# A change to a kernel

A Trainium2 kernel in raw Bass. Each change is traced through the code before it is run; then its result is given, and at the end why.

## The kernel

This version passes the check below. Parts that the changes do not touch are left out, as marked.

~~~python
from contextlib import ExitStack
import numpy as np
import concourse.bass as bass
from concourse import mybir
F32 = mybir.dt.float32
F32R = mybir.dt.float32r
BF16 = mybir.dt.bfloat16
I32 = mybir.dt.int32
U32 = mybir.dt.uint32
ALU = mybir.AluOpType
ACT = mybir.ActivationFunctionType
AX = mybir.AxisListType
P = 128
D = 512
KD = D // P
# ... lines 16 to 32 left out
    def __init__(self, filled, freed, items, before=0):
        assert items % len(filled) == 0 and before % len(filled) == 0
        self.before = before // len(filled)
# ... lines 36 to 49 left out
    def sem(name):
        taken.append(nc.alloc_semaphore(prefix + name))
        return taken[-1]
# ... lines 53 to 67 left out
        eng.scalar_tensor_tensor(out=y, in0=a, scalar=1.5, in1=y, op0=ALU.add, op1=ALU.mult).then_inc(sem, c.inc())
def layer_norm_scales(eng, sem, c, x, st, w, out, tiles=slice(0, NT)):
# ... lines 70 to 78 left out
    eng.scalar_tensor_tensor(out=w[1], in0=w[1], scalar=0.25, in1=w[1],
                             op0=ALU.mult, op1=ALU.mult).then_inc(sem, c.inc())
    eng.wait_ge(sem, c.now)
    eng.scalar_tensor_tensor(out=w[0], in0=w[0], scalar=1.0 / D, in1=w[1],
# ... lines 83 to 88 left out
    eng.scalar_tensor_tensor(out=out[:, :, 1], in0=w[2], scalar=-0.5, in1=w[3],
                             op0=ALU.mult, op1=ALU.mult).then_inc(sem, c.inc())
# ... lines 91 to 95 left out
        sem = semaphores(nc, ctx, "su_")
# ... lines 97 to 113 left out
def split_weights(nc, name, parts, raw, sync, vector, gpsimd, scalar=None):
    with ExitStack() as ctx:
        sem = semaphores(nc, ctx, name)
# ... lines 117 to 132 left out
        def _(eng):
            for i in range(len(parts)):
                _, hi, _, r = views(i)
                eng.wait_ge(loaded[i % 2], 16 * (i // 2 + 1))
                eng.activation(hi, r, ACT.Copy).then_inc(hi_done, 1)
# ... lines 138 to 158 left out
    sb = lambda name, shape, dt=F32: ctx.enter_context(nc.sbuf_tensor(name, shape, dt))
# ... lines 160 to 163 left out
    sem = semaphores(nc, ctx, "rt_")
# ... lines 165 to 185 left out
        eng.scalar_tensor_tensor(out=A, in0=U, scalar=-HI, in1=A, op0=ALU.mult, op1=ALU.add).then_inc(vdone, c.inc())
        eng.wait_ge(vdone, c.now)
        eng.scalar_tensor_tensor(out=A, in0=U, scalar=-LO, in1=A, op0=ALU.mult, op1=ALU.add).then_inc(vdone, c.inc())
        eng.wait_ge(vdone, c.now)
        PI = 3.1415925
        eng.tensor_scalar(A, A, PI, -PI, ALU.min, ALU.max).then_inc(vdone, c.inc())
        assert c.now == angles_ready
    def tables(eng):
        eng.wait_ge(sdone, 1)
        cs = CS[:, :, :, :].rearrange("p t c (a i) -> p t c a i", i=2)
        both = lambda k: sn[:, k].rearrange("p t c h -> p t (c h)")
        for i in range(2):
            eng.tensor_copy(cs[:, :, 0, :, i], both(1)).then_inc(vdone, c.inc())
            eng.tensor_scalar(cs[:, :, 1, :, i], both(0), -1.0 if i == 0 else 1.0, None,
                              ALU.mult).then_inc(vdone, c.inc())
        eng.wait_ge(vdone, c.now)
    def sines(eng):
        eng.wait_ge(vdone, angles_ready)
        eng.activation(sn[:, :, :, :, :].rearrange("p a t c h -> p (a t c h)"),
                       ang[:, :, :, :, :].rearrange("p a t c h -> p (a t c h)"), ACT.Sin).then_inc(sdone, 1)
    return load, angles, sines, tables
def rope_attention(nc, core, ctx_d, pos, Wq, Wkv, Wout, bout, gate, add_column, columns_added):
    H, HD = 32, 16
    R = 2 * HD
    PAIRS = H // 2
    HALF = PAIRS // 2
    QUADS = H // 4
    LEAD = 2
    OH = 8
    NO = H // OH
    SLOTS = OH // 2
    NP_, NPT = 4, 10
    NW_ = 3
    VW = 3 * HD
    SCALE = 1.0 / HD ** 0.5
    END = B * PAIRS
    ITEMS_AT = {-15: ("X0",), -14: (("Q0", 0, 2),), -13: (("Q0", 2, 4), "C"), -12: ("X1", "K0"), -11: (("Q1", 0, 1),),
                -10: (("Q1", 1, 3),), -9: (("Q1", 3, 4), ("K1", 0, 1)), -8: (("K1", 1, 2), "q0a"), -7: ("k0ha",),
                -6: ("k0la", "V0"), -5: ("q1a", "V1"), -4: ("k1ha", "k1la"), -2: ("q0b",), -1: ("q1b",), 0: ("k0hb",),
                1: ("k0lb",), 2: ("k1hb",), 4: ("k1lb",), 28: (("O0", 0, 1),), 29: (("O0", 1, 2),), 30: (("O0", 2, 4),),
                31: (("O1", 0, 2),), 32: (("O1", 2, 4),)}
    LAST_AT = {19: ("O0",), 20: ("O1",)}
    TERMS = {"Q": KD, "K": KC, "V": KC, "O": KD}
# ... lines 229 to 237 stand in the diff
        for b in range(B):
            at = s - PAIRS * b
            named = ITEMS_AT.get(at, ()) if b < B - 1 or at < PAIRS else LAST_AT.get(at, ())
            for n in named:
                n, i, j = (n, 0, TERMS.get(n[0], 1)) if isinstance(n, str) else n
                found.append((0 if i else 1 if n[0] in "qk" else 2, b, n, i, j))
        return [f[1:] for f in sorted(found, key=lambda f: f[0])]
    def items(s):
        return [(b, n) for b, n, i, j in pieces(s) if j == TERMS.get(n[0], 1)]
    def due(s, table):
        return [(b, table[s - PAIRS * b]) for b in range(B) if s - PAIRS * b in table]
    number = {}
    for s_ in range(FIRST, LAST):
        for b_, n_, i_, j_ in pieces(s_):
            if i_ == 0:
                number[b_, n_] = len(number)
    with ExitStack() as ctx:
        sb = lambda name, shape, dt=F32: ctx.enter_context(nc.sbuf_tensor("a_" + name, shape, dt))
        sem = semaphores(nc, ctx, "a_")
        wq, wkv, wo = sb("wq", [P, KD, D]), sb("wkv", [P, KC, 2 * D]), sb("wo", [P, KD, D])
        CS = sb("cs", [P, NT, 2, 2 * 8])
        lnsc, st, llw = sb("lnsc", [P, NT, 2]), sb("st", [P, NT, 6]), sb("llw", [P, 5, NT])
        brow, blow, bias = sb("brow", [1, D]), sb("blow", [1, D], F32R), sb("bias", [2, D], F32R)
        one, ones = sb("one", [2, P]), sb("ones", [2, P], F32R)
        ctxb = sb("ctx", [P, BT, CD])
        xn = sb("xn", [P, BT, D])
        xT, cT = sb("xT", [P, KD, S]), sb("cT", [P, KC, S])
        rot, tmp = sb("rot", [P, 2, D]), sb("tmp", [P, 2, D])
        hlq, hlk = sb("hlq", [P, 2, H, 2, HD]), sb("hlk", [P, 2, 2, H, 2, HD])
        qT, khT, klT = [sb(n, [P, QUADS, S], F32R) for n in ("qT", "khT", "klT")]
        V = [sb(f"V{i}", [P, BT, PAIRS * VW]) for i in range(2)]
        nm = sb("nm", [P, 4, 2, BT])
        den, rec = sb("den", [P, H, BT]), sb("rec", [P, H, BT])
        Pr = sb("P", [P, NP_, BT, S])
        PT = sb("PT", [P, NPT, BT, S])
        recw, recT = sb("recw", [P, 2, BT, OH, HD]), sb("recT", [P, 2, S])
        aT = [sb(f"aT{i}", [P, NO, S]) for i in range(2)]
        W = [ctx.enter_context(nc.psum_tensor(f"a_W{i}", [P, 512], F32)) for i in range(NW_)]
        SC = [ctx.enter_context(nc.psum_tensor(f"a_SC{i}", [P, 512], F32)) for i in range(2)]
        T_ = [ctx.enter_context(nc.psum_tensor(f"a_T{i}", [P, 512], F32)) for i in range(2)]
        O = ctx.enter_context(nc.psum_tensor("a_O", [P, 512], F32))
        wq_in, wkv_in, wo_in, row_in, bias_set, bias_in = [
            sem(n) for n in ("wq_in", "wkv_in", "wo_in", "row_in", "bias_set", "bias_in")]
# ... lines 281 to 348 left out
        def _(eng):
# ... lines 350 to 371 left out
            for s in range(FIRST, LAST):
                for b, n in due(s, ROTATE_AT):
# ... lines 374 to 383 left out
        def _(eng):
# ... lines 385 to 452 left out
            for s in range(FIRST, LAST):
# ... lines 454 to 463 left out
                for b, n in due(s, ROTATE_AT):
# ... lines 465 to 467 left out
                for b, n in due(s, LOW_AT):
# ... lines 469 to 473 left out
        def _(eng):
# ... lines 475 to 483 left out
            def turned_back(g):
                eng.wait_ge(turned[1], g + 1)
                until_weighted(eng, g)
                eng.activation(PT[:, (2 * g + 1) % NPT, :, :].rearrange("p t s -> p (t s)"), T_[1][:, :],
                               ACT.Copy).then_inc(pt_done[1], 1)
            def turned_denominators(n):
                eng.wait_ge(weighted_done, n + 1)
                ge(eng, att_ready, n - 1)
                eng.activation(recT[:, n % 2, :], O[:, S:2 * S], ACT.Copy).then_inc(rec_turned, 1)
            def turned_context(b):
# ... lines 494 to 496 left out
                eng.activation(cT[:, :, :].rearrange("p k (t n) -> p t k n", t=BT),
                               bank((b, "C"))[:, :].rearrange("p (t k n) -> p t k n", t=BT, k=KC),
                               ACT.Copy).then_inc(*freed((b, "C")))
            def turned_tokens_(b, n):
# ... lines 501 to 504 left out
                eng.activation(xT[:, :, t * P:(t + 1) * P], bank((b, n))[:, :].rearrange("p (k n) -> p k n", k=KD),
                               ACT.Copy).then_inc(*freed((b, n)))
            def high_part(b, n):
# ... lines 508 to 510 left out
                eng.activation(part(n, 0).bitcast(F32R), as_part(n, rot[:, n % 2, :]), ACT.Copy).then_inc(hi_done, 1)
            def unit(b, n):
                filled(eng, (b, n))
                until_scored(eng, b, "ab".index(n[-1]))
                eng.activation(unit_target(n), bank((b, n))[:, :].rearrange("p (g n) -> p g n", g=QUADS // 2),
                               ACT.Copy).then_inc(*freed((b, n)))
            def values(b, n):
                filled(eng, (b, n))
                ge(eng, weighted_done, NO * (b - 1))
                eng.activation(V[b % 2][:, int(n[1]), :].rearrange("p (a c e) -> p a c e", c=3, e=HD)[:, :, 0:3:2, :],
                               bank((b, n))[:, :].rearrange("p (a c e) -> p a c e", c=2, e=HD),
                               ACT.Copy).then_inc(*freed((b, n)))
            sines(eng)
            eng.wait_ge(consts, 3)
            for s in range(FIRST, LAST):
# ... lines 526 to 541 left out
                for b, n in due(s, HIGH_AT):
                    high_part(b, n)
        @block.tensor
        def _(eng):
# ... lines 546 to 567 left out
            def item(b, n, i0, i1):
# ... lines 569 to 582 left out
                if n[0] in "KV":
# ... lines 584 to 586 left out
                    product(it, [(cT[:, k, tok(t)], wkv[:, k, i * D:(i + 1) * D]) for k in range(KC)], i0, i1)
# ... lines 588 to 661 left out
def expert_ffn(nc, core, w_gate, wg, wu, wd, sg, su, sd, gate):
    E, K, I = wg.shape[0], 4, wg.shape[2]
# ... lines 664 to 674 left out
    GATE, UP, DOWN = KD * GE, KD * I, J * D
# ... lines 676 to 692 left out
    xn_rows = nc.dram_tensor("b_xn_rows", [T + BLOCK, D], F32, kind="Internal").ap()
    y_rows = nc.dram_tensor("b_y_rows", [T + BLOCK, D], F32, kind="Internal").ap()
    core.xn_rows, core.y_rows = xn_rows, y_rows
    slots = nc.dram_tensor("b_slots", [PADS + BLOCK, 2], F32, kind="Internal").ap()
    with ExitStack() as ctx:
        sb = lambda n, shape, dt=F32: ctx.enter_context(nc.sbuf_tensor("b_" + n, shape, dt))
        sem = semaphores(nc, ctx, "b_")
# ... lines 700 to 703 left out
        xg = sb("xg", [P, RING, D])
# ... lines 705 to 707 left out
        ysb = sb("ysb", [P, RING, D])
        entry = sb("entry", [P, ENT, 2, 2])
        lnsc, st, lw = sb("lnsc", [P, NT, 2]), sb("st", [P, NT, 6]), sb("lw", [P, 5, NT])
        gw = sb("gw", [E, D])
        zero, empty = sb("zero", [P, D]), sb("empty", [P, BLOCK, 2])
# ... lines 713 to 741 left out
        gw_in, gw_turned, gw_ready = sem("gw_in"), sem("gw_turned"), sem("gw_ready")
# ... lines 743 to 764 left out
        def down_rows(w, j, n):
            return w[0:n, GATE + UP + j * D:GATE + UP + (j + 1) * D]
# ... lines 767 to 769 left out
        def _(eng):
            def weights(s, g_, u_, d_):
# ... lines 772 to 776 left out
                eng.dma_start(r[:, GATE + UP:GATE + UP + 2 * D].rearrange("p (j n) -> p j n", j=2),
                              d_[0:2 * P, :].rearrange("(j p) n -> p j n", p=P)).then_inc(raw_in[s % 2], 16)
                eng.dma_start(r[0:TAIL, GATE + UP + 2 * D:RAW], d_[2 * P:I, :]).then_inc(raw_in[s % 2], 16)
# ... lines 780 to 783 left out
            def routed_weights(s):
# ... lines 785 to 788 left out
                whole = lambda w3: w3[bass.ds(e, 1)].rearrange("o (k p) n -> p (o k) n", p=P)
                weights(s, whole(wg), whole(wu), wd[bass.ds(e, 1)].rearrange("o i n -> (o i) n"))
            def entries(r):
# ... lines 792 to 794 left out
                eng.dma_start(entry[:, r % ENT, :, :], slots[bass.ds(at, BLOCK), :]
                              .rearrange("(h p) c -> p h c", p=P)).then_inc(entry_in[r % ENT], 16)
            eng.dma_start(gw[:, :], w_gate).then_inc(gw_in, 16)
# ... lines 798 to 839 left out
        def _(eng):
# ... lines 841 to 860 left out
            def send_entries(g):
                eng.wait_ge(ent_ready, g + 1)
                for t in range(GT * g, GT * g + GT):
                    for k in range(K):
                        eng.indirect_dma_start(
                            out=slots, out_offset=bass.IndirectOffsetOnAxis(ap=at_u[:, t, k:k + 1], axis=0),
                            in_=ent[:, t, k, :], in_offset=None).then_inc(ent_sent, 16)
            def gather(v):
# ... lines 869 to 872 left out
                eng.indirect_dma_start(
                    out=xg[:, v % RING, :], out_offset=None, in_=xn_rows,
                    in_offset=bass.IndirectOffsetOnAxis(ap=entry[:, r % ENT, h, 1:2].bitcast(U32), axis=0)
                ).then_inc(x_got[v % RING], 16)
            def add_rows(v):
# ... lines 878 to 881 left out
                eng.indirect_dma_start(
                    out=y_rows, out_offset=bass.IndirectOffsetOnAxis(ap=entry[:, r % ENT, h, 1:2].bitcast(U32), axis=0),
# ... lines 884 to 900 left out
        def _(eng):
# ... lines 902 to 978 left out
            eng.wait_ge(gw_in, 16)
            for k in range(KD):
                m = eng.transpose(R[:, k * E:(k + 1) * E], gw[:, k * P:(k + 1) * P], core.ident[0:E, 0:E])
            m.then_inc(gw_turned, 1)
# ... lines 983 to 998 left out
        def _(eng):
            def split_high(s, i):
# ... lines 1001 to 1005 left out
                eng.activation(wh[s % 2][:, cols], raw[s % 2][:, cols], ACT.Copy).then_inc(w_hi, 1)
            def copy_out(v):
# ... lines 1008 to 1012 left out
                eng.activation(ysb[:, v % RING, :], Y[v % 2][:, :], ACT.Copy).then_inc(y_free, 1)
            def tokens_high(v):
                eng.wait_ge(turned, v + 1)
                ge(eng, up_done, v - 1)
                eng.activation(xh[:, v % 2].rearrange("p k n -> p (k n)"), XT[:, :], ACT.Copy).then_inc(x_hi, 1)
            def acts_high(v):
                eng.wait_ge(a_turned, v + 1)
                ge(eng, y_done, v - 1)
                eng.activation(ah[:, v % 2, :], AT[:, 0:J * P], ACT.Copy).then_inc(a_hi, 1)
            def gate_silu(v):
                eng.wait_ge(g_done, v + 1)
                ge(eng, act_done, v - 1)
                if v < NT:
                    eng.activation(lg[:, v, :], G[v % 2][:, I:GE], ACT.Copy)
                eng.activation(silu[:, v % 2, :], G[v % 2][:, 0:I], ACT.Silu).then_inc(silu_done, 1)
            eng.wait_ge(gw_turned, 1)
            eng.wait_ge(raw_in[0], 64)
            eng.activation(raw[0][:, 0:GATE].rearrange("p (k n) -> p k n", k=KD)[:, :, I:GE],
                           R[:, 0:KD * E].rearrange("p (k n) -> p k n", k=KD), ACT.Copy).then_inc(gw_ready, 1)
            eng.wait_ge(gw_ready, 1)
# ... lines 1033 to 1035 left out
            for u in range(-2, NU + 1):
# ... lines 1037 to 1055 left out
                if u == 22:
                    eng.wait_ge(plan_turned, 1)
                    eng.activation(plan_i[:, :, :].rearrange("o a n -> o (a n)"), R[0:1, 0:128],
                                   ACT.Copy).then_inc(plan_known, 1)
# ... lines 1060 to 1227 left out
def normed_attention(nc, core, ctx_d, Wq, bq, Wk, bk, Wv, bv, Wkv_dca, bkv_dca, qn_w, qn_b, kn_w, kn_b,
# ... lines 1229 to 1253 left out
    HIGH_AT = {-10: 0, -9: 1, -8: 2, -7: 3}
    LOW_AT = {-9: 0, -8: 1, -7: 2, -6: 3}
# ... lines 1256 to 1262 left out
    def due(s, table):
        return [(b, table[s - PAIRS * b]) for b in range(B) if s - PAIRS * b in table]
# ... lines 1265 to 1268 left out
    with ExitStack() as ctx:
        sb = lambda name, shape, dt=F32: ctx.enter_context(nc.sbuf_tensor("c_" + name, shape, dt))
        sem = semaphores(nc, ctx, "c_")
        wq, wo = sb("wq", [P, KD, D]), sb("wo", [P, KD, D])
        wkv, wdc = sb("wkv", [P, KC, 2 * D]), sb("wdc", [P, KC, 2 * D])
        lnsc, st, llw = sb("lnsc", [P, NT, 2]), sb("st", [P, NT, 6]), sb("llw", [P, 5, NT])
        mean = sb("mean", [P, KD * H])
        bias = sb("bias", [4, 4, D], F32R)
# ... lines 1277 to 1280 left out
        xn = sb("xn", [P, BT, D])
        xT = sb("xT", [P, KD, S])
        cT, cD = [sb(f"cT{i}", [P, KC, S]) for i in range(2)], [sb(f"cD{i}", [P, KC, P]) for i in range(2)]
        cen, sq = sb("cen", [P, 4, D]), sb("sq", [P, 2, D])
# ... lines 1285 to 1287 left out
        V = [sb(f"V{i}", [P, BT, D]) for i in range(2)]
        nm = sb("nm", [P, 4, 2, BT, 2])
        den, rec, ratio = sb("den", [P, H, BT, 2]), sb("rec", [P, H, BT, 2]), sb("ratio", [P, 2, 2, BT])
        Pr = sb("P", [P, NP_, BT, S])
# ... lines 1292 to 1349 left out
        def _(eng):
# ... lines 1351 to 1361 left out
            pieces = [(0, 1, bq, 0), (0, 1, bo_d, 3), (1, 2, bkv_dca[0:D], 1), (1, 2, bkv_dca[D:2 * D], 2)]
            for r0, r1, src, kind in pieces:
                eng.dma_start(brow[r0:r1, kind, :], src.partition_broadcast(1)).then_inc(rows_in, 16)
            for half, b_ in enumerate((bk, bv)):
                v = b_.rearrange("(h s e) -> s h e", s=2, e=HD)
                cols = slice(half * D // 2, (half + 1) * D // 2)
# ... lines 1368 to 1370 left out
            eng.dma_start(wkv[:, :, 0:D], kview(Wk)).then_inc(wkv_in, 16)
            eng.dma_start(wkv[:, :, D:2 * D], kview(Wv)).then_inc(wkv_in, 16)
# ... lines 1373 to 1456 left out
        def _(eng):
# ... lines 1458 to 1489 left out
            centred(wdc[:, :, 0:D].rearrange("p k (h e) -> p k h e", e=HD), KC, H)
# ... lines 1491 to 1552 left out
            for s in range(FIRST, LAST):
# ... lines 1554 to 1568 left out
                for b, n in due(s, LOW_AT):
# ... lines 1570 to 1576 left out
        def _(eng):
# ... lines 1578 to 1591 left out
            def turned_back(g):
                eng.wait_ge(turned[1], g + 1)
                ge(eng, weighted_done, (g - NPT // 2) // 2 + 1)
                eng.activation(PT[:, (2 * g + 1) % NPT, :, :].rearrange("p t s -> p (t s)"), T[1][:, :],
                               ACT.Copy).then_inc(pt_done[1], 1)
            def turned_denominators(n):
                eng.wait_ge(weighted_done, n + 1)
                ge(eng, att_ready, n - 1)
                eng.activation(recT[:, n % 2, :], O[:, S:2 * S], ACT.Copy).then_inc(rec_turned, 1)
            def turned_context(b):
# ... lines 1602 to 1606 left out
                eng.activation(c_[:, :, 0:P], w[:, 0], ACT.Copy)
                eng.activation(c_[:, :, P:MAIN], w[:, 1, :, 0:MT], ACT.Copy)
                eng.activation(d_[:, :, MT:P], w[:, 1, :, MT:P], ACT.Copy).then_inc(*freed((b, "C")))
            def turned_tokens_(b, n):
# ... lines 1611 to 1614 left out
                eng.activation(xT[:, :, t * P:(t + 1) * P], bank((b, n))[:, :].rearrange("p (k n) -> p k n", k=KD),
                               ACT.Copy).then_inc(*freed((b, n)))
            def deviations(b, n):
# ... lines 1618 to 1620 left out
                eng.activation(cen[:, i, :], bank((b, n))[:, :], ACT.Copy).then_inc(cen_done, 1)
                eng.wait_ge(cen_done, 4 * b + i + 1)
                eng.sem_inc(We[number[b, n] % NW_], 1)
            def high_part(b, n):
# ... lines 1625 to 1628 left out
                eng.activation(part(n, 0).bitcast(F32R), as_part(n, cen[:, n, :]), ACT.Copy).then_inc(hi_done, 1)
            def unit(b, n):
                filled(eng, (b, n))
                until_scored(eng, b, "ab".index(n[-1]))
                eng.activation(unit_target(n), bank((b, n))[:, :].rearrange("p (g n) -> p g n", g=HALF),
                               ACT.Copy).then_inc(*freed((b, n)))
            def values(b, n):
                filled(eng, (b, n))
                ge(eng, weighted_done, NQ * (b - 1))
                eng.activation(V[b % 2][:, int(n[1]), :], bank((b, n))[:, :], ACT.Copy).then_inc(*freed((b, n)))
            eng.wait_ge(consts, 6)
            for s in range(FIRST, LAST):
# ... lines 1641 to 1658 left out
                for b, n in due(s, HIGH_AT):
                    high_part(b, n)
        @block.tensor
        def _(eng):
# ... lines 1663 to 1682 left out
            def item(b, n):
# ... lines 1684 to 1697 left out
                if n[0] in "KV":
# ... lines 1699 to 1702 left out
                    if t:
                        terms += [(cD[b % 2][:, k, :], wdc[:, k, i * D:(i + 1) * D]) for k in range(KC)]
# ... lines 1705 to 1773 left out
def add_column(eng, core, table, scattered, c):
    if c:
        eng.wait_ge(scattered, 16 * c)
    eng.indirect_dma_start(out=table, out_offset=bass.IndirectOffsetOnAxis(ap=core.place_rows[:, c:c + 1], axis=0),
                           in_=core.place_sums[:, c, :], in_offset=None, compute_op=ALU.add).then_inc(scattered, 16)
def scatter_tables(nc, core, x, W, atoms, eaw, importance, mask_idx, table):
    E, A = eaw.shape
    NS = mask_idx.shape[0]
    C = NS // P
    H = D
    NP = 3
    NW = 512
    with ExitStack() as ctx:
        sb = lambda n, shape, dt=F32: ctx.enter_context(nc.sbuf_tensor("st_" + n, shape, dt))
        sem = semaphores(nc, ctx, "st_")
# ... lines 1789 to 1820 left out
        def _(eng):
# ... lines 1822 to 1831 left out
            eng.dma_start(table[H * H:H * H + NS, :].rearrange("(p r) e -> p (r e)", p=P), zeros[:, :]).then_inc(zeroed, 16)
            for k in range(KD):
                eng.wait_ge(wide_ready, k + 1)
                eng.dma_start(table[k * P * H:(k + 1) * P * H, :].rearrange("(p r) e -> p (r e)", p=P),
# ... lines 1836 to 1849 left out
        def _(eng):
# ... lines 1851 to 1853 left out
            eng.activation(eaT[:, :], tb[:, :], ACT.Copy).then_inc(aseq, 1)
            eng.wait_ge(imp_in, 16)
            eng.activation(imp[:, :], imp[:, :], ACT.Sigmoid).then_inc(aseq, 1)
            for k in range(KD):
                eng.wait_ge(w_turned, k + 1)
                eng.activation(wide[:, k], wb[k % 3][:, :].unsqueeze(2).to_broadcast([P, H, E]), ACT.Copy).then_inc(wide_ready, 1)
# ... lines 1860 to 1921 left out
            eng.wait_ge(w_in, 16)
            for k in range(3):
                turn_maps(k)
            eng.wait_ge(atoms_in, 16)
            eng.wait_ge(aseq, 2)
            for i in range(NS // NW):
                if i >= 2:
                    eng.wait_ge(delta_used, i - 1)
                eng.matmul(delta[i % 2][:, :], eaT[:, :], at_[:, i * NW:(i + 1) * NW],
                           start=True, stop=True).then_inc(delta_done, 1)
            eng.wait_ge(wide_ready, 1)
            turn_maps(3)
            eng.wait_ge(eqm_ready, 2)
            eng.wait_ge(consts, 2)
            for a in range(C):
                eng.matmul(dups[:, a:a + 1], eqm[:, a, :], ones[:, :], start=True, stop=True)
            eng.wait_ge(delta_used, NS // NW)
            for a in range(C):
                m = eng.transpose(wT[:, a * E:(a + 1) * E], wgt[:, a::C], core.ident[0:E, 0:E])
            m.then_inc(wT_done, 1)
            eng.wait_ge(parts_ready, 1)
            eng.wait_ge(wide_ready, KD)
            W_ = NP * E
            for a in range(C):
                o = acc[a // HALF][:, (a % HALF) * W_:(a % HALF + 1) * W_]
                m = eng.matmul(o, eq[:, a, :], parts[:, a, :, :].rearrange("p q e -> p (q e)"), start=True, stop=True)
            m.then_inc(summed, 1)
def routed_maps(nc, core, gate_w, table, out):
    E, K = gate_w.shape[0], 2
    BLOCK = P
    NR = (T * K + E * (BLOCK - 1)) // BLOCK
    REGION = T
    PADS = E * REGION
    GT = 4
    NG = NT // GT
    XR, ENT, RING = 4, 6, 4
    AHEAD = 2
    CONSTS = 7
    assert NR <= 64
    def ge(eng, sem, n):
        if n > 0:
            eng.wait_ge(sem, n)
    xn_rows, y_rows = core.xn_rows, core.y_rows
    slots = nc.dram_tensor("d_slots", [PADS + BLOCK, 2], F32, kind="Internal").ap()
# ... lines 1966 to 1972 stand in the diff
        raw, gwT = sb("raw", [E, D]), sb("gwT", [P, KD, E])
        lg, p, ex, rank = sb("lg", [P, NT, E]), sb("p", [P, GT, E]), sb("ex", [P, GT, E]), sb("rank", [P, GT, E])
        m1, s1 = sb("m1", [P, GT]), sb("s1", [P, GT])
        tri = sb("tri", [P, E, E])
        gt, eq = sb("gt", [P, GT, E, E], BF16), sb("eq", [P, GT, E, E], BF16)
        mask = sb("mask", [P, NT, E], BF16)
        earlier, ones = sb("earlier", [P, P], BF16), sb("ones", [P, P], BF16)
        none = sb("none", [P, GT * E], BF16)
        empty = sb("empty", [P, BLOCK, 2])
        region_i, region = sb("region_i", [P, E], I32), sb("region", [P, E])
        expert_i, expert = sb("expert_i", [P, E], I32), sb("expert", [P, E])
        at_step_i, at_step = sb("at_step_i", [P, 1], I32), sb("at_step", [P, 1])
        token = sb("token", [P, NT, K], I32)
        slot, sel = sb("slot", [P, GT, E]), sb("sel", [P, GT, E])
        at_k = sb("at_k", [P, GT, K])
        at_u = sb("at_u", [P, NT, K], U32)
        ent = sb("ent", [P, NT, K, 2])
        nb_i, nb, base, end = (sb("nb_i", [P, E], I32), sb("nb", [P, E]), sb("base", [P, E]), sb("end", [P, E]))
        nb_p, inside, t_e = sb("nb_p", [P, E, E]), sb("inside", [P, 2, E]), sb("t_e", [P, E])
        plan = sb("plan", [P, 4])
        plan_i = sb("plan_i", [1, 2, 64], I32)
        entry = sb("entry", [P, ENT, 2])
        xg, ysb = sb("xg", [P, RING, D]), sb("ysb", [P, RING, D])
        XT = [ctx.enter_context(nc.psum_tensor(f"d_XT{i}", [P, KD * P], F32)) for i in range(2)]
        LG = [ctx.enter_context(nc.psum_tensor(f"d_LG{i}", [P, 512], F32)) for i in range(2)]
        R = ctx.enter_context(nc.psum_tensor("d_R", [P, 512], F32))
# ... lines 1999 to 2005 stand in the diff
            sem(n) for n in ("xn_ready", "turned", "copied", "lg_done", "lg_kept")]
        xn_kept = [sem(f"xn_kept{i}") for i in range(XR)]
        shifted, exped, mask_ready, counted, counts_used = [
            sem(n) for n in ("shifted", "exped", "mask_ready", "counted", "counts_used")]
        ent_ready, ent_sent = sem("ent_ready"), sem("ent_sent")
        plan_ready, plan_turned, plan_known = sem("plan_ready"), sem("plan_turned"), sem("plan_known")
        entry_in, x_got = [sem(f"entry_in{i}") for i in range(ENT)], [sem(f"x_got{i}") for i in range(RING)]
        rows_turned, rows_copied, y_done, y_scaled, y_sent, stored = [
            sem(n) for n in ("rows_turned", "rows_copied", "y_done", "y_scaled", "y_sent", "stored")]
        block = ctx.enter_context(nc.Block())
        @block.sync
        def _(eng):
            def entries(r):
# ... lines 2019 to 2024 stand in the diff
            eng.dma_start(flat, empty[:, :, :].rearrange("p r c -> p (r c)")).then_inc(slots_cleared, 16)
            eng.dma_start(slots[PADS:PADS + BLOCK, :].rearrange("(o r) c -> o (r c)", o=1),
                          empty[0:1, :, :].rearrange("p r c -> p (r c)")).then_inc(slots_cleared, 16)
            for k in range(KD):
                eng.dma_start(y_rows[k * 4 * P:(k + 1) * 4 * P, :].rearrange("(t p) d -> p t d", p=P),
                              core.X[:, 4 * k:4 * k + 4, :]).then_inc(x_kept, 16)
# ... lines 2031 to 2038 stand in the diff
                entries(r)
            eng.wait_ge(y_sent, 16 * NR)
            of = out.rearrange("b s d -> (b s) d")
            for q in range(4):
                rows = slice(q * 4 * P, (q + 1) * 4 * P)
                eng.dma_start(of[rows, :], y_rows[rows, :]).then_inc(stored, 16)
            eng.wait_ge(stored, 64)
        @block.gpsimd
        def _(eng):
            eng.memset(empty[:, :, 0:1], 0.0).then_inc(empty_set, 1)
            eng.iota(empty[:, :, 1:2].bitcast(I32), pattern=[[1, BLOCK], [0, 1]], base=T,
                     channel_multiplier=0).then_inc(empty_set, 1)
            eng.memset(tri[:, :, :], 1.0).then_inc(consts, 1)
            eng.memset(earlier[:, :], 1.0).then_inc(consts, 1)
            eng.memset(ones[:, :], 1.0).then_inc(consts, 1)
            eng.memset(none[:, :], 0.0).then_inc(consts, 1)
            eng.iota(region_i[:, :], pattern=[[REGION, E]], base=0, channel_multiplier=0).then_inc(consts, 1)
            eng.iota(expert_i[:, :], pattern=[[1, E]], base=0, channel_multiplier=0).then_inc(consts, 1)
            eng.iota(at_step_i[:, :], pattern=[[1, 1]], base=0, channel_multiplier=1).then_inc(consts, 1)
            eng.iota(token[:, :, :], pattern=[[P, NT], [0, K]], base=0, channel_multiplier=1).then_inc(consts, 1)
            eng.wait_ge(consts, CONSTS + 1)
            eng.affine_select(out=tri[:, :, :], in_=tri[:, :, :], compare_op=ALU.is_gt, fill=0.0, base=0,
                              pattern=[[1, E], [-1, E]], channel_multiplier=0).then_inc(consts, 1)
            eng.affine_select(out=earlier[:, :], in_=earlier[:, :], compare_op=ALU.is_gt, fill=0.0, base=0,
                              pattern=[[1, P]], channel_multiplier=-1).then_inc(consts, 1)
            def send_entries(g):
                eng.wait_ge(ent_ready, g + 1)
                for t in range(GT * g, GT * g + GT):
                    for k in range(K):
                        eng.indirect_dma_start(
                            out=slots, out_offset=bass.IndirectOffsetOnAxis(ap=at_u[:, t, k:k + 1], axis=0),
                            in_=ent[:, t, k, :], in_offset=None).then_inc(ent_sent, 16)
            def gather(r):
                ge(eng, rows_turned, r - RING + 1)
                eng.wait_ge(entry_in[r % ENT], 16 * (r // ENT + 1))
                eng.indirect_dma_start(
                    out=xg[:, r % RING, :], out_offset=None, in_=xn_rows,
                    in_offset=bass.IndirectOffsetOnAxis(ap=entry[:, r % ENT, 1:2].bitcast(U32), axis=0)
                ).then_inc(x_got[r % RING], 16)
            def add_rows(r):
                eng.wait_ge(y_scaled, r + 1)
                ge(eng, y_sent, 16 * r)
                eng.indirect_dma_start(
                    out=y_rows, out_offset=bass.IndirectOffsetOnAxis(ap=entry[:, r % ENT, 1:2].bitcast(U32), axis=0),
# ... lines 2083 to 2093 left out
                    add_rows(r)
            eng.wait_ge(y_sent, 16 * NR)
        @block.tensor
        def _(eng):
            def turn_tokens(t):
                eng.wait_ge(xn_ready, t + 1)
                ge(eng, copied, t - 1)
                for k in range(KD):
                    m = eng.transpose(XT[t % 2][:, k * P:(k + 1) * P], xn[:, t % XR, k * P:(k + 1) * P], core.ident[:, :])
                m.then_inc(turned, 1)
            def logits(t):
                g = t // GT
                eng.wait_ge(gw_ready, 1)
                eng.wait_ge(copied, t + 1)
                if t % GT == 0:
                    ge(eng, lg_kept, g - 1)
                o = LG[g % 2][:, t % GT * E:(t % GT + 1) * E]
                for k in range(KD):
                    m = eng.matmul(o, xT[:, t % 2, k, :], gwT[:, k, :], start=(k == 0), stop=(k == KD - 1))
                m.then_inc(lg_done, 1)
            def count_chosen(g):
                eng.wait_ge(mask_ready, g + 1)
                ge(eng, counts_used, g)
                eng.matmul(counts, earlier[:, :], mask[:, GT * g:GT * g + GT, :].rearrange("p t e -> p (t e)"),
                           start=True, stop=False)
                for t in range(GT * g + GT - 1):
                    a = max(t + 1 - GT * g, 0)
                    eng.matmul(counts[:, a * E:GT * E].rearrange("p (t e) -> p t e", e=E), ones[:, :],
                               mask[:, t:t + 1, :].to_broadcast([P, GT - a, E]), start=False, stop=False)
                m = eng.matmul(counts, ones[:, :], none[:, :], start=False, stop=True)
                if g == NG - 1:
                    for t in range(NT):
                        m = eng.matmul(totals, ones[:, :], mask[:, t, :], start=(t == 0), stop=(t == NT - 1))
                m.then_inc(counted, 1)
            def turn_rows(r):
                eng.wait_ge(x_got[r % RING], 16 * (r // RING + 1))
                ge(eng, rows_copied, r - 1)
                for k in range(KD):
                    m = eng.transpose(XT[r % 2][:, k * P:(k + 1) * P], xg[:, r % RING, k * P:(k + 1) * P],
                                      core.ident[:, :])
                m.then_inc(rows_turned, 1)
            def maps(r):
                e = eng.value_load(plan_i[0:1, 0, r:r + 1], min_val=0, max_val=E - 1)
                eng.wait_ge(rows_copied, r + 1)
# ... lines 2138 to 2144 stand in the diff
            for k in range(KD):
                m = eng.transpose(R[:, k * E:(k + 1) * E], raw[:, k * P:(k + 1) * P], core.ident[0:E, 0:E])
            m.then_inc(gw_turned, 1)
            for t in range(NT + 8):
                if t < NT:
                    turn_tokens(t)
                if 0 <= t - 1 < NT:
                    logits(t - 1)
                if t >= GT + 3 and t % GT == 3 and t // GT <= NG:
                    count_chosen(t // GT - 1)
            eng.wait_ge(plan_ready, 1)
            for i in range(2):
# ... lines 2157 to 2163 stand in the diff
                    turn_rows(r + 1)
                maps(r)
        @block.scalar
        def _(eng):
            def tokens_copied(t):
                eng.wait_ge(turned, t + 1)
                ge(eng, lg_done, t - 1)
                eng.activation(xT[:, t % 2].rearrange("p k n -> p (k n)"), XT[t % 2][:, :], ACT.Copy).then_inc(copied, 1)
            def logits_kept(g):
                eng.wait_ge(lg_done, GT * (g + 1))
                eng.activation(lg[:, GT * g:GT * g + GT, :].rearrange("p t e -> p (t e)"), LG[g % 2][:, 0:GT * E],
                               ACT.Copy).then_inc(lg_kept, 1)
            def exponentials(g):
                eng.wait_ge(shifted, g + 1)
                eng.activation(ex[:, :, :], ex[:, :, :], ACT.Exp).then_inc(exped, 1)
            def rows_copied_(r):
                eng.wait_ge(rows_turned, r + 1)
                ge(eng, y_done, r - 1)
                eng.activation(xT[:, r % 2].rearrange("p k n -> p (k n)"), XT[r % 2][:, :],
                               ACT.Copy).then_inc(rows_copied, 1)
            eng.wait_ge(gw_turned, 1)
            eng.activation(gwT[:, :, :].rearrange("p k e -> p (k e)"), R[:, 0:KD * E], ACT.Copy).then_inc(gw_ready, 1)
            for t in range(NT + 3):
                if t < NT:
                    tokens_copied(t)
                if t >= GT + 1 and t % GT == 1:
                    logits_kept(t // GT - 1)
                if t >= GT + 2 and t % GT == 2:
# ... lines 2192 to 2197 stand in the diff
        @block.vector
        def _(eng):
            c = Count()
            bc = lambda a: a.unsqueeze(2).to_broadcast([P, GT, E])
            def normed(t):
                if t >= XR:
                    eng.wait_ge(turned, t - XR + 1)
                    eng.wait_ge(xn_kept[t % XR], 16 * (t // XR))
                eng.tensor_scalar(xn[:, t % XR, :], core.X[:, t, :], lnsc[:, t, 0:1], lnsc[:, t, 1:2],
                                  ALU.mult, ALU.add).then_inc(xn_ready, 1)
            def shift_logits(g):
                eng.wait_ge(lg_kept, g + 1)
                eng.wait_ge(vseq, c.now)
                eng.tensor_scalar(p[:, :, :], lg[:, GT * g:GT * g + GT, :], 50.0, -50.0,
                                  ALU.min, ALU.max).then_inc(vseq, c.inc())
                eng.wait_ge(vseq, c.now)
                eng.tensor_reduce(m1[:, :], p[:, :, :], AX.X, ALU.max).then_inc(vseq, c.inc())
                eng.wait_ge(vseq, c.now)
                eng.tensor_tensor(ex[:, :, :], p[:, :, :], bc(m1[:, :]), ALU.subtract).then_inc(shifted, 1)
                eng.wait_ge(consts, CONSTS + 2)
                chosen_part(eng, vseq, c, p[:, :, :], E, tri[:, :, :], gt[:, :, :, :], eq[:, :, :, :])
                eng.wait_ge(vseq, c.now)
                eng.tensor_tensor(gt[:, :, :, :], gt[:, :, :, :], eq[:, :, :, :], ALU.add).then_inc(vseq, c.inc())
                eng.wait_ge(vseq, c.now)
                eng.tensor_reduce(rank[:, :, :], gt[:, :, :, :], AX.X, ALU.add).then_inc(vseq, c.inc())
                eng.wait_ge(vseq, c.now)
                eng.tensor_scalar(mask[:, GT * g:GT * g + GT, :], rank[:, :, :], K - 0.5, None,
                                  ALU.is_lt).then_inc(mask_ready, 1)
            def weights(g):
                eng.wait_ge(exped, g + 1)
                eng.scalar_tensor_tensor(out=p[:, :, :], in0=rank[:, :, :], scalar=K - 0.5, in1=ex[:, :, :],
                                         op0=ALU.is_lt, op1=ALU.mult).then_inc(vseq, c.inc())
                eng.wait_ge(vseq, c.now)
                eng.tensor_reduce(s1[:, :], p[:, :, :], AX.X, ALU.add).then_inc(vseq, c.inc())
                eng.wait_ge(vseq, c.now)
                eng.reciprocal(m1[:, :], s1[:, :]).then_inc(vseq, c.inc())
                eng.wait_ge(vseq, c.now)
                eng.tensor_scalar(m1[:, :], m1[:, :], core.gates[:, 3:4], None, ALU.mult).then_inc(vseq, c.inc())
                eng.wait_ge(vseq, c.now)
                eng.tensor_tensor(p[:, :, :], p[:, :, :], bc(m1[:, :]), ALU.mult).then_inc(vseq, c.inc())
            def places(g):
                tiles = slice(GT * g, GT * g + GT)
                eng.wait_ge(counted, g + 1)
                eng.tensor_tensor(slot[:, :, :], counts.rearrange("p (t e) -> p t e", e=E),
# ... lines 2242 to 2266 left out
                eng.tensor_tensor(nb_p[:, :, :], tri[:, :, :], nb[:, :].unsqueeze(1).to_broadcast([P, E, E]),
                                  ALU.mult).then_inc(vseq, c.inc())
                eng.wait_ge(vseq, c.now)
                eng.tensor_reduce(base[:, :], nb_p[:, :, :], AX.X, ALU.add).then_inc(vseq, c.inc())
                eng.wait_ge(vseq, c.now)
                eng.tensor_tensor(end[:, :], base[:, :], nb[:, :], ALU.add).then_inc(vseq, c.inc())
                eng.tensor_scalar(inside[:, 0, :], base[:, :], at_step[:, 0:1], None, ALU.is_le).then_inc(vseq, c.inc())
                eng.wait_ge(vseq, c.now)
                eng.tensor_scalar(inside[:, 1, :], end[:, :], at_step[:, 0:1], None, ALU.is_le).then_inc(vseq, c.inc())
                eng.scalar_tensor_tensor(out=t_e[:, :], in0=base[:, :], scalar=-float(BLOCK), in1=region[:, :],
                                         op0=ALU.mult, op1=ALU.add).then_inc(vseq, c.inc())
                eng.wait_ge(vseq, c.now)
                eng.tensor_tensor(inside[:, 0, :], inside[:, 0, :], inside[:, 1, :], ALU.subtract).then_inc(vseq, c.inc())
                eng.wait_ge(vseq, c.now)
                eng.tensor_tensor(inside[:, 1, :], inside[:, 0, :], expert[:, :], ALU.mult).then_inc(vseq, c.inc())
                eng.tensor_tensor(t_e[:, :], inside[:, 0, :], t_e[:, :], ALU.mult).then_inc(vseq, c.inc())
                eng.tensor_reduce(plan[:, 2:3], inside[:, 0, :], AX.X, ALU.add).then_inc(vseq, c.inc())
                eng.tensor_scalar(plan[:, 3:4], at_step[:, 0:1], float(BLOCK), -float(PADS),
                                  ALU.mult, ALU.add).then_inc(vseq, c.inc())
                eng.wait_ge(vseq, c.now)
                eng.tensor_reduce(plan[:, 0:1], inside[:, 1, :], AX.X, ALU.add).then_inc(vseq, c.inc())
                eng.tensor_reduce(plan[:, 1:2], t_e[:, :], AX.X, ALU.add).then_inc(vseq, c.inc())
                eng.tensor_tensor(plan[:, 2:3], plan[:, 2:3], plan[:, 3:4], ALU.mult).then_inc(vseq, c.inc())
                eng.wait_ge(vseq, c.now)
                eng.tensor_tensor(plan[:, 1:2], plan[:, 1:2], plan[:, 2:3], ALU.add).then_inc(vseq, c.inc())
                eng.wait_ge(vseq, c.now)
                eng.tensor_scalar(plan[:, 1:2], plan[:, 1:2], float(PADS), None, ALU.add).then_inc(plan_ready, 1)
            def scaled(r):
                eng.wait_ge(y_done, r + 1)
                ge(eng, y_sent, 16 * (r - RING + 1))
                eng.tensor_scalar(ysb[:, r % RING, :], Y[r % 2][:, :], entry[:, r % ENT, 0:1], None,
                                  ALU.mult).then_inc(y_scaled, 1)
            layer_norm_scales(eng, vseq, c, core.X, st, lw, lnsc)
            eng.wait_ge(consts, CONSTS + 3)
            eng.tensor_copy(region[:, :], region_i[:, :]).then_inc(vseq, c.inc())
            eng.tensor_copy(expert[:, :], expert_i[:, :]).then_inc(vseq, c.inc())
            eng.tensor_copy(at_step[:, :], at_step_i[:, :]).then_inc(vseq, c.inc())
            eng.wait_ge(vseq, c.now)
            for t in range(NT + 8):
                if t < NT:
                    normed(t)
                if t >= GT + 2 and t % GT == 2 and t // GT <= NG:
                    shift_logits(t // GT - 1)
                    weights(t // GT - 1)
# ... lines 2311 to 2316 stand in the diff
    attn0, ffn0, attn1, ffn1, out = args[0:4], args[4:11], args[11:27], args[27:33], args[33]
    gate_w, W, atoms, atom_weights, importance, mask_idx = ffn1
    core = Core()
    table = nc.dram_tensor("table", [D * D + mask_idx.shape[0], atom_weights.shape[0]], F32, kind="Internal").ap()
    with ExitStack() as ctx:
        core.X = ctx.enter_context(nc.sbuf_tensor("X", [P, NT, D], F32))
        core.ident = ctx.enter_context(nc.sbuf_tensor("ident", [P, P], F32))
        core.gates = ctx.enter_context(nc.sbuf_tensor("gates", [P, 4], F32))
        setup(nc, core, g_xattn, g_ffn)
        with ExitStack() as c2:
            places = mask_idx.shape[0] // P
            core.place_sums = c2.enter_context(nc.sbuf_tensor("place_sums", [P, places, atom_weights.shape[0]], F32))
            core.place_rows = c2.enter_context(nc.sbuf_tensor("place_rows", [P, places], U32))
            scattered = semaphores(nc, c2, "")("scattered")
            scatter_tables(nc, core, x, W, atoms, atom_weights, importance, mask_idx, table)
            rope_attention(nc, core, ctx_1024, fside_BxSx2_0, *attn0, core.gates[:, 0:1],
                           lambda eng, c: add_column(eng, core, table, scattered, c),
                           lambda eng: eng.wait_ge(scattered, 16 * places))
        expert_ffn(nc, core, *ffn0, core.gates[:, 2:3])
        normed_attention(nc, core, ctx_1024, *attn1, core.gates[:, 1:2])
        routed_maps(nc, core, gate_w, table, out)
_INS = ["x", "ctx_1024", "fside_BxSx2_0", "g_xattn", "g_ffn"] \
    + ["L0_xattn_" + n for n in ("Wq", "Wkv", "Wout", "bout")] \
    + ["L0_ffn_" + n for n in ("w_gate", "wg", "wu", "wd", "sg", "su", "sd")] \
    + ["L1_xattn_" + n for n in ("Wq", "bq", "Wk", "bk", "Wv", "bv", "Wkv_dca", "bkv_dca", "qn_w", "qn_b", "kn_w", "kn_b",
                                 "kn_dca_w", "kn_dca_b", "Wo", "bo")] \
    + ["L1_ffn_" + n for n in ("gate_w", "W", "atoms", "expert_atom_weights", "importance", "mask_idx")]
def kernel(**inputs):
    import concourse.bacc as _bacc
    from concourse.bass_utils import run_bass_kernel_spmd as _run
    nc = _bacc.Bacc("TRN2", target_bir_lowering=False, num_devices=1)
    arrays, args = {}, []
    for name in _INS:
        a = np.ascontiguousarray(inputs[name])
        arrays[f"in_{name}"] = a
        args.append(nc.dram_tensor(f"in_{name}", a.shape, mybir.dt.from_np(a.dtype), kind="ExternalInput").ap())
    out = nc.dram_tensor("out", (B, S, D), F32, kind="ExternalOutput").ap()
    program(nc, *args, out)
    r = _run(nc, [arrays], core_ids=[0])
    return r.results[0]["out"]
~~~

## The check

Each version is built for the chip and then run in the instruction-level simulator with its race detector on. The run must end, and the outputs must be finite and agree with the reference within bounds. A version can fail by a data race, a semaphore race, a deadlock, NaN or inf, wrong values, a read of memory that it has not written, or a refusal by the build. The simulator fills memory that was never written with NaN and refuses most reads of bytes that still belong to an earlier tile.

## Change 1, to the kernel above

~~~diff
--- before.py
+++ after.py
@@ -229,9 +229,9 @@
     FIRST, LAST = -21, END + 5
     TOKENS = -21
     ROTATED = ("q0", "k0", "q1", "k1")
-    ROTATE_AT = {-12: 0, -11: 1, -8: 2, -7: 3}
-    HIGH_AT = {-11: 0, -10: 1, -7: 2, -6: 3}
-    LOW_AT = {-10: 0, -9: 1, -6: 2, -5: 3}
+    ROTATE_AT = {-13: 0, -12: 1, -9: 2, -8: 3}
+    HIGH_AT = {-12: 0, -11: 1, -8: 2, -7: 3}
+    LOW_AT = {-11: 0, -10: 1, -7: 2, -6: 3}
     COLUMN_AT = {3: 0, 7: 1, 11: 2, 15: 3}
     def pieces(s):
         found = []
@@ -1966,7 +1966,7 @@
     with ExitStack() as ctx:
         sb = lambda n, shape, dt=F32: ctx.enter_context(nc.sbuf_tensor("d_" + n, shape, dt))
         sem = semaphores(nc, ctx, "d_")
-        M = sb("M", [P, KD, D, E])
+        M, Me = sb("M", [P, 2, D, E]), sb("Me", [P, E, KD, D])
         lnsc, st, lw = sb("lnsc", [P, NT, 2]), sb("st", [P, NT, 6]), sb("lw", [P, 5, NT])
         xn = sb("xn", [P, XR, D])
         xT = sb("xT", [P, 2, KD, P])
@@ -1999,7 +1999,8 @@
         Y = [ctx.enter_context(nc.psum_tensor(f"d_Y{i}", [P, D], F32)) for i in range(2)]
         counts = R[:, 0:GT * E]
         totals = R[:, GT * E:GT * E + E]
-        gw_in, gw_turned, gw_ready, m_in = [sem(n) for n in ("gw_in", "gw_turned", "gw_ready", "m_in")]
+        gw_in, gw_turned, gw_ready, m_kept = [sem(n) for n in ("gw_in", "gw_turned", "gw_ready", "m_kept")]
+        m_in = [sem(f"m_in{k}") for k in range(KD)]
         x_kept, empty_set, slots_cleared, consts, vseq = [
             sem(n) for n in ("x_kept", "empty_set", "slots_cleared", "consts", "vseq")]
         xn_ready, turned, copied, lg_done, lg_kept = [
@@ -2019,6 +2020,9 @@
                 ge(eng, y_sent, 16 * (r - ENT + 1))
                 at = eng.value_load(plan_i[0:1, 1, r:r + 1], min_val=0, max_val=PADS)
                 eng.dma_start(entry[:, r % ENT, :], slots[bass.ds(at, BLOCK), :]).then_inc(entry_in[r % ENT], 16)
+            def map_rows(k):
+                eng.dma_start(M[:, k % 2].rearrange("p r e -> p (r e)"),
+                              table[k * P * D:(k + 1) * P * D, :].rearrange("(p r) e -> p (r e)", p=P)).then_inc(m_in[k], 16)
             eng.dma_start(raw[:, :], gate_w).then_inc(gw_in, 16)
             eng.wait_ge(empty_set, 2)
             flat = slots[0:PADS, :].rearrange("(p r) c -> p (r c)", p=P)
@@ -2031,8 +2035,11 @@
                 for t in range(4 * k, 4 * k + 4):
                     eng.wait_ge(xn_ready, t + 1)
                     eng.dma_start(xn_rows[t * P:(t + 1) * P, :], xn[:, t % XR, :]).then_inc(xn_kept[t % XR], 16)
-                eng.dma_start(M[:, k].rearrange("p r e -> p (r e)"),
-                              table[k * P * D:(k + 1) * P * D, :].rearrange("(p r) e -> p (r e)", p=P)).then_inc(m_in, 16)
+                if k < 2:
+                    map_rows(k)
+            for k in range(2, KD):
+                eng.wait_ge(m_kept, 2 * (k - 1))
+                map_rows(k)
             eng.wait_ge(plan_known, 1)
             eng.wait_ge(ent_sent, 16 * NT * K)
             for r in range(NR):
@@ -2138,7 +2145,7 @@
                 ge(eng, y_scaled, r - 1)
                 for k in range(KD):
                     m = eng.matmul(Y[r % 2][:, :], xT[:, r % 2, k, :],
-                                   M[:, k, :, bass.ds(e, 1)].rearrange("p r o -> p (r o)"),
+                                   Me[:, bass.ds(e, 1), k, :].rearrange("p o d -> p (o d)"),
                                    start=(k == 0), stop=(k == KD - 1))
                 m.then_inc(y_done, 1)
             eng.wait_ge(gw_in, 16)
@@ -2157,7 +2164,7 @@
                 m = eng.transpose(R[0:1, i * 64:(i + 1) * 64], plan[0:64, i:i + 1], core.ident[0:64, 0:64])
             m.then_inc(plan_turned, 1)
             eng.wait_ge(plan_known, 1)
-            eng.wait_ge(m_in, 64)
+            eng.wait_ge(m_kept, 2 * KD)
             turn_rows(0)
             for r in range(NR):
                 if r + 1 < NR:
@@ -2192,6 +2199,10 @@
                     exponentials(t // GT - 1)
             eng.wait_ge(plan_turned, 1)
             eng.activation(plan_i[:, :, :].rearrange("o a n -> o (a n)"), R[0:1, 0:128], ACT.Copy).then_inc(plan_known, 1)
+            for k in range(KD):
+                eng.wait_ge(m_in[k], 16)
+                eng.activation(Me[:, 0:E // 2, k, :], M[:, k % 2, :, 0:E // 2].rearrange("p r e -> p e r"),
+                               ACT.Copy).then_inc(m_kept, 1)
             eng.wait_ge(lg_done, NT)
             for r in range(NR):
                 rows_copied_(r)
@@ -2311,6 +2322,9 @@
                 if t >= GT + 3 and t % GT == 3 and t // GT <= NG:
                     places(t // GT - 1)
             make_plan()
+            for k in range(KD):
+                eng.wait_ge(m_in[k], 16)
+                eng.tensor_copy(Me[:, E // 2:E, k, :], M[:, k % 2, :, E // 2:E].rearrange("p r e -> p e r")).then_inc(m_kept, 1)
             for r in range(NR):
                 scaled(r)
 def program(nc, x, ctx_1024, fside_BxSx2_0, g_xattn, g_ffn, *args):
~~~

### Trace

1. The diff, in order.
 - Hunk 1 (`rope_attention`): `ROTATE_AT`, `HIGH_AT` and `LOW_AT` move one step earlier. They touch `rot`, `tmp`, `hlq`, `hlk`, the W banks and `hi_done`.
 - Hunk 2 (`routed_maps`): `M` shrinks to `[P, 2, D, E]`; new `Me` is `[P, E, KD, D]`.
 - Hunk 3: `m_in` becomes four semaphores; new `m_kept`.
 - Hunks 4 and 5 (sync): `map_rows(k)` writes `M[:, k % 2]`. k = 0, 1 go in the old loop; k = 2, 3 go after `wait_ge(m_kept, 2 * (k - 1))`.
 - Hunks 6 and 7 (tensor): the moving operand becomes `Me[:, bass.ds(e, 1), k, :]`; the wait becomes `m_kept >= 2 * KD`.
 - Hunk 8 (scalar): four copies of experts 0 to E/2, each incrementing `m_kept`.
 - Hunk 9 (vector): four copies of experts E/2 to E, each incrementing `m_kept`.

2. Rotation schedule, producer side. In batch 0, Q0 ends at -14/-13, K0 at -12, Q1 at -9 and K1 at -8. The new rotations stand at -13 (q0), -12 (k0), -9 (q1) and -8 (k1), so each is in the step where its product ends. Can this form a cycle? The bank order by `number` is X0=0, Q0=1, C=2, X1=3, K0=4, Q1=5, K1=6, q0a=7. With three banks, K0 takes bank 1 from Q0, which is now freed at -13. q0a takes bank 1 from K0, freed at -12. In step -8 `pieces` sorts the K1 remainder (key 0) before q0a (key 1), so K1 does not wait behind q0a. High parts come one step after rotations, at -12, -11, -8, -7; low parts come one step after those. The printed tables form no cycle. The bodies of the vector and gpsimd steps are left out.

3. Rotation schedule, reuse side. `rot[:, 0]` is read by low q0 at -11 and rewritten by rotate q1 at -9, the same distance of two steps as before. For the next batch, high q0 falls at 16 - 12 = 4, and the q reads end at -1 (`q1b`). High k0 falls at 5; `k0lb` is at 1. High k1 falls at 9; `k1lb` is at 4. The readers q0a (-8), k0ha (-7), q1a (-5) and k1ha (-4) all stand after their low parts at -11, -10, -7 and -6. The order q0, k0, q1, k1 is unchanged, so the counts on `hi_done` keep their meaning. No fault is seen here.

4. Space. The old M takes 4·512·E·4 = 8192·E bytes per partition; the new pair takes 4096·E + 8192·E. E is not printed as a number. `assert NR <= 64` with T = 2048 and K = 2 only bounds E to about 32. At E = 8 the pair is 98304 bytes. X is 32768, `xg` and `ysb` 16384, `xn` 8192, `xT` 4096, `raw` 2048, and the rest a few KiB, about 165 KiB in all against roughly 208 KiB. At E = 16 the pair alone would be 196608 bytes and would not fit with X. The `acc` tiles hold HALF·3·E columns in a bank of 512. `COLUMN_AT` gives four columns per batch, and B is 8, so C = 32 and HALF = 16 look likely; that requires E ≤ 10. E = 8 is the likely value, and the space then fits.

5. Values. The DMA puts table row (k·128 + p)·512 + r into `M[p, k % 2, r, :]`. The copies put it at `Me[p, e, k, r]`. The matmul reads `Me[:, e, k, :]`, 512 contiguous fp32 columns, and contracts over p. This is the former `M[p, k, r, e]`. Scalar covers `0:E // 2` and vector `E // 2:E`, so all of Me is written before `m_kept` reaches 8. The tensor engine's wait for 8 needs every increment, so its reads are ordered. Both copies read and write SBUF fp32, which the engines allow.

6. Deadlock among the new waits. Sync issues maps 0 and 1 without needing `m_kept`, inside the k loop that also stores xn. It then waits for 2 and 4 before `wait_ge(plan_known, 1)`. Scalar increments `plan_known` before its copies and needs only `m_in[k]`. Vector reaches its copies after `make_plan()`. With every increment made, both waits are reached: map 2 needs two increments, which need only maps 0 and 1. There is no cycle.

7. Is slot 0 free when `m_kept >= 2` passes? The intended two increments are scalar's k = 0 and vector's k = 0. The increments are
 - scalar: `.then_inc(m_kept, 1)` after `wait_ge(m_in[k], 16)` for k = 0, 1, 2, 3;
 - vector: the same, on the same semaphore.
 `m_in[0]` and `m_in[1]` both fill early, because sync issues `map_rows(0)` and `map_rows(1)` before any wait on `m_kept`. Scalar may therefore finish k = 0 and k = 1 and bring `m_kept` to 2 with vector still at k = 0. The reverse also holds: `make_plan` ends with `plan_ready`, then the tensor engine transposes and scalar copies `plan_i`, so vector starts its copies first. It may finish two of them before scalar's first.

8. Does any other line order the two engines inside this window? Scalar's start waits for `plan_turned`, which follows vector's `plan_ready`. That orders scalar's copies after the plan, not after vector's copy of k = 0. Vector waits on nothing from scalar between its copies. The Trainium skill's overview says each engine has its own instruction stream and synchronizes only through semaphores. So nothing forbids (vector 0, vector 1) or (scalar 0, scalar 1) as the pair that meets the wait.

9. The wait for 4 at k = 3 needs both engines past k = 1. One engine cannot pass k = 1 until map 2 is in, but after map 2 arrives one engine can contribute three increments (k = 0, 1, 2) and the other one (k = 0). The value is then 4 while the slower engine still has to read slot 1 for k = 1. The same fault recurs.

10. Consequence. The wait on `m_kept` in sync can be met by different increments, and the DMA `map_rows(2)` then writes `M[:, 0]`, possibly under the slower engine's read of experts in map 0. The wait itself is the ambiguous point and comes before that DMA. The unordered write against the read of M is the same fault seen from the memory side.

11. Remaining places. `m_in[k]` has one DMA of 16 each and waits for exactly 16, so it is clean. `Me` halves are disjoint. The `R` bank is read by scalar for `plan_i` before its copies, as it was.

12. Weighing. Steps 2 to 6 leave no firm fault beyond an unprinted E. Steps 7 to 9 show a shared counter on two engines with intermediate waits at 2 and 4, and its ambiguity exists on every schedule. The forecast is a semaphore race at the wait on `m_kept`; the data race on M is second.

Verdict before the run: it fails with a semaphore race (chance of passing: 5 in 100).

### Result

The version failed with a semaphore race.

~~~text
SemaphoreRace: SP (I-31207) waits for semaphore $103 d_m_kept >= 2, which can be met by DVE (I-34859) (incremented it to 1), DVE (I-34861) (incremented it to 2) and also by Activation (I-34395) (incremented it to 3), Activation (I-34397) (incremented it to 4): on hardware the wait may pass after either.
~~~

## Trying a fix

Step 7 found this fault. The message is its vector-first case: DVE (I-34859, I-34861) brings `d_m_kept` to 2, while Activation (I-34395, I-34397) supplies 3 and 4. Step 9's wait for 4 has the same slip. The repair tried here uses one counter per engine at every wait.

~~~diff
--- before.py
+++ after.py
@@ -2000,5 +2000,6 @@
         counts = R[:, 0:GT * E]
         totals = R[:, GT * E:GT * E + E]
-        gw_in, gw_turned, gw_ready, m_kept = [sem(n) for n in ("gw_in", "gw_turned", "gw_ready", "m_kept")]
+        gw_in, gw_turned, gw_ready = [sem(n) for n in ("gw_in", "gw_turned", "gw_ready")]
+        m_kept = [sem(f"m_kept{i}") for i in range(2)]
         m_in = [sem(f"m_in{k}") for k in range(KD)]
         x_kept, empty_set, slots_cleared, consts, vseq = [
@@ -2039,5 +2040,6 @@
                     map_rows(k)
             for k in range(2, KD):
-                eng.wait_ge(m_kept, 2 * (k - 1))
+                for i in range(2):
+                    eng.wait_ge(m_kept[i], k - 1)
                 map_rows(k)
             eng.wait_ge(plan_known, 1)
@@ -2165,5 +2167,6 @@
             m.then_inc(plan_turned, 1)
             eng.wait_ge(plan_known, 1)
-            eng.wait_ge(m_kept, 2 * KD)
+            for i in range(2):
+                eng.wait_ge(m_kept[i], KD)
             turn_rows(0)
             for r in range(NR):
@@ -2203,5 +2206,5 @@
                 eng.wait_ge(m_in[k], 16)
                 eng.activation(Me[:, 0:E // 2, k, :], M[:, k % 2, :, 0:E // 2].rearrange("p r e -> p e r"),
-                               ACT.Copy).then_inc(m_kept, 1)
+                               ACT.Copy).then_inc(m_kept[0], 1)
             eng.wait_ge(lg_done, NT)
             for r in range(NR):
@@ -2325,5 +2328,5 @@
             for k in range(KD):
                 eng.wait_ge(m_in[k], 16)
-                eng.tensor_copy(Me[:, E // 2:E, k, :], M[:, k % 2, :, E // 2:E].rearrange("p r e -> p e r")).then_inc(m_kept, 1)
+                eng.tensor_copy(Me[:, E // 2:E, k, :], M[:, k % 2, :, E // 2:E].rearrange("p r e -> p e r")).then_inc(m_kept[1], 1)
             for r in range(NR):
                 scaled(r)
~~~

Scalar alone raises `m_kept[0]`, and vector alone raises `m_kept[1]`, each in copy order. Waiting for k - 1 on both proves that both halves of the old map in the slot were read; waiting for `KD` on both covers all of `Me`. Each engine makes four increments, so no wait is unreachable. One semaphore is added and no tile grows. The remaining risk is a hidden fault in the rotation schedule's left-out bodies. Chance of passing: 91 in 100.

The patched version passed the check.

The run confirms that no race shows once each engine counts its own copies; the patched version was not run on a chip. The patch cures the fault and keeps both map buffers and the earlier rotations, giving up nothing of the change. The final wait, `eng.wait_ge(m_kept, 2 * KD)`, was sound, since it needed all eight increments; it is split only because the counter is. No other printed wait needs mending.

## Why change 1 failed

The message reports a wait for 2 that two different pairs of increments can meet. An increment that a wait did not count is safe when it is ordered after the wait, or after the increments that the wait counted. Activation's two are ordered after neither, so the count of 2 does not prove that both engines have read map 0. Before the change `M` held all four maps and no slot was reused, so no DMA had to wait for readers.

A chip is exposed too (not run): the Trainium skill's architecture overview says engines run in parallel, ordered only by semaphores, and nothing else orders Activation's read before the DMA.

The trace in hindsight. The forecast was right. Step 7 decided it, by asking which increments can bring `m_kept` to 2, and it foresaw the order in the message. Step 9's three plus one recounts to 4, though the message names only the wait for 2. Steps 2 and 3 rested on left-out step bodies, and step 4 guessed E = 8. The run reached the simulator, so space was granted, and the patched version, which keeps the earlier rotations and both map buffers, passes: the doubts on schedule, space and layout are settled for the simulator. The data race on `M` that step 10 names is the same fault seen from memory, and the patched version does not have it.

To carry over. When a buffer becomes a ring whose slots two engines read, check whether any increments other than the intended ones can make up the refill's wait count on a shared semaphore: two from one engine at the wait for 2, or three and one at the wait for 4. Such a count does not prove the slower engine's read, unless the increments it did not count are ordered after the wait or after those it counted. The full total does prove it.
